# Setup stage of a four-layer graph-attention kernel: adjacency and feature loading, empty-row detection, and where the first layer waits for its features

A Trainium2 kernel in raw Bass, reviewed for correctness before it was run.

## The reference

~~~python
import numpy as np
import jax
import jax.numpy as jnp
def _softmax(x, axis=-1):
    return jax.nn.softmax(x, axis=axis)
def _gelu(x):
    return jax.nn.gelu(x, approximate=True)
def _silu(x):
    return jax.nn.silu(x)
def _sigmoid(x):
    return jax.nn.sigmoid(x)
def _layernorm(x, axis=-1, eps=1e-5):
    m = jnp.mean(x, axis=axis, keepdims=True)
    v = jnp.var(x, axis=axis, keepdims=True)
    return (x - m) / jnp.sqrt(v + eps)
def _scatter_add(tgt, idx, src, axis=0):
    return tgt.at[idx].add(src)
def _segment_sum(src, seg, n):
    return jax.ops.segment_sum(src, seg, n)
kernel_name = 'mk_adj_preln_d4_adj_128_61317d'
def setup_inputs(seed: int = 0):
    np.random.seed(seed)
    _w = jnp.asarray
    def _rec_inputs():
        import jax
        import jax.numpy as jnp
        _gk = jax.random.key(seed)
        x = -0.0005207 + 1.001 * jax.random.normal(jax.random.fold_in(_gk, 1), (16, 1024, 128), jnp.float32)
        _a = jax.random.bernoulli(jax.random.fold_in(_gk, 2), 0.03125, (1024, 1024))
        adj = _a.astype(jnp.int32)
        return x, adj
    x, adj = _rec_inputs()
    def _L0_gnn_setup():
        import jax, jax.numpy as jnp
        import numpy as np
        NEG_BIG = -9000000000000000.0
        LEAKY_SLOPE = 0.2
        key = jax.random.key(seed)
        k1, k2, k3, k4 = jax.random.split(key, 4)
        B, N, F_in, F_out = (8, 2048, 128, 128)
        h = jax.random.normal(k1, (B, N, F_in), dtype=jnp.float32)
        adj = jax.random.randint(k2, (N, N), 0, 2).astype(jnp.int32)
        W = jax.random.normal(k3, (F_in, F_out), dtype=jnp.float32) * 0.05
        a = jax.random.normal(k4, (2 * F_out,), dtype=jnp.float32) * 0.05
        return {'h': h, 'adj': adj, 'W': W, 'a': a}
    _L0_gnn_all = _L0_gnn_setup()
    _L0_gnn_in = {k: v for k, v in _L0_gnn_all.items() if k in ('W', 'a', )}
    del _L0_gnn_all
    def _L1_gnn_setup():
        import jax, jax.numpy as jnp
        import numpy as np
        NEG_BIG = -9000000000000000.0
        ALPHA = 0.2
        key = jax.random.key(seed)
        k = jax.random.split(key, 6)
        B, N, D, H = (1, 4096, 128, 8)
        x = jax.random.normal(k[0], (B, N, D), dtype=jnp.float32)
        adj = jax.random.randint(k[1], (N, N), 0, 2, dtype=jnp.int32)
        W = jax.random.normal(k[2], (H, D, D), dtype=jnp.float32) * 0.1
        a = jax.random.normal(k[3], (H, 2 * D, 1), dtype=jnp.float32) * 0.1
        avg_w = jax.random.normal(k[4], (1, H), dtype=jnp.float32) * 0.3
        avg_b = jax.random.normal(k[5], (1,), dtype=jnp.float32) * 0.1
        return {'x': x, 'adj': adj, 'W': W, 'a': a, 'avg_w': avg_w, 'avg_b': avg_b}
    _L1_gnn_all = _L1_gnn_setup()
    _L1_gnn_in = {k: v for k, v in _L1_gnn_all.items() if k in ('W', 'a', 'avg_w', 'avg_b', )}
    del _L1_gnn_all
    def _L2_gnn_setup():
        import jax, jax.numpy as jnp
        import numpy as np
        NEG_BIG = -9000000000000000.0
        key = jax.random.key(seed)
        k1, k2, k3, k4 = jax.random.split(key, 4)
        B, N, C, D = (8, 2048, 128, 128)
        x = jax.random.normal(k1, (B, N, C), dtype=jnp.float32)
        adj = jax.random.randint(k2, (N, N), 0, 2, dtype=jnp.int32)
        W = jax.random.normal(k3, (D, C), dtype=jnp.float32) * (1.0 / np.sqrt(C))
        a = jax.random.normal(k4, (1, 2 * D), dtype=jnp.float32) * (1.0 / np.sqrt(2 * D))
        return {'x': x, 'adj': adj, 'W': W, 'a': a}
    _L2_gnn_all = _L2_gnn_setup()
    _L2_gnn_in = {k: v for k, v in _L2_gnn_all.items() if k in ('W', 'a', )}
    del _L2_gnn_all
    def _L3_gnn_setup():
        import jax, jax.numpy as jnp
        import numpy as np
        B, N, F_IN, F_OUT = (8, 2048, 128, 128)
        key = jax.random.key(seed)
        k1, k2, k3, k4 = jax.random.split(key, 4)
        x = jax.random.normal(k1, (B, N, F_IN), dtype=jnp.float32)
        adj = jax.random.randint(k2, (N, N), 0, 2, dtype=jnp.int32)
        W = jax.random.normal(k3, (F_OUT, F_IN), dtype=jnp.float32) * 0.05
        a = jax.random.normal(k4, (2 * F_OUT, 1), dtype=jnp.float32) * 0.05
        return {'x': x, 'adj': adj, 'W': W, 'a': a}
    _L3_gnn_all = _L3_gnn_setup()
    _L3_gnn_in = {k: v for k, v in _L3_gnn_all.items() if k in ('W', 'a', )}
    del _L3_gnn_all
    return {
        "x": x,
        "adj": adj,
        "L0_gnn_W": _L0_gnn_in["W"],
        "L0_gnn_a": _L0_gnn_in["a"],
        "L1_gnn_W": _L1_gnn_in["W"],
        "L1_gnn_a": _L1_gnn_in["a"],
        "L1_gnn_avg_w": _L1_gnn_in["avg_w"],
        "L1_gnn_avg_b": _L1_gnn_in["avg_b"],
        "L2_gnn_W": _L2_gnn_in["W"],
        "L2_gnn_a": _L2_gnn_in["a"],
        "L3_gnn_W": _L3_gnn_in["W"],
        "L3_gnn_a": _L3_gnn_in["a"],
    }
def reference(x, adj, L0_gnn_W, L0_gnn_a, L1_gnn_W, L1_gnn_a, L1_gnn_avg_w, L1_gnn_avg_b, L2_gnn_W, L2_gnn_a, L3_gnn_W, L3_gnn_a):
    import jax
    import jax.numpy as jnp
    def _L0_gnn_ref(h, adj, W, a):
        import jax, jax.numpy as jnp
        import numpy as np
        NEG_BIG = -9000000000000000.0
        LEAKY_SLOPE = 0.2
        Wh = jnp.einsum('bnf,fo->bno', h, W)
        F_out = Wh.shape[-1]
        a_src, a_dst = (a[:F_out], a[F_out:])
        s_src = jnp.einsum('bnf,f->bn', Wh, a_src)
        s_dst = jnp.einsum('bnf,f->bn', Wh, a_dst)
        e = jax.nn.leaky_relu(s_src[:, :, None] + s_dst[:, None, :], negative_slope=LEAKY_SLOPE)
        masked = jnp.where(adj[None, :, :] > 0, e, NEG_BIG)
        attention = jax.nn.softmax(masked, axis=-1)
        h_prime = jnp.einsum('bij,bjf->bif', attention, Wh)
        return h_prime
    def _L1_gnn_ref(x, adj, W, a, avg_w, avg_b):
        import jax, jax.numpy as jnp
        import numpy as np
        NEG_BIG = -9000000000000000.0
        ALPHA = 0.2
        D = W.shape[-1]
        hW = jnp.einsum('bnd,hde->hbne', x, W)
        a1 = a[:, :D, 0]
        a2 = a[:, D:, 0]
        s1 = jnp.einsum('hbnd,hd->hbn', hW, a1)
        s2 = jnp.einsum('hbnd,hd->hbn', hW, a2)
        e = s1[..., :, None] + s2[..., None, :]
        e = jax.nn.leaky_relu(e, ALPHA)
        e = jax.nn.softmax(e, axis=-1)
        att = jnp.where(adj > 0, e, jnp.float32(NEG_BIG))
        out_h = jax.nn.sigmoid(jnp.einsum('hbnm,hbmd->hbnd', att, hW))
        out = jnp.einsum('hbnd,h->bnd', out_h, avg_w[0]) + avg_b[0]
        return out
    def _L2_gnn_ref(x, adj, W, a):
        import jax, jax.numpy as jnp
        import numpy as np
        NEG_BIG = -9000000000000000.0
        Wh = jnp.einsum('bnc,dc->bnd', x, W)
        D = Wh.shape[-1]
        a1, a2 = (a[0, :D], a[0, D:])
        f1 = Wh @ a1
        f2 = Wh @ a2
        e = jax.nn.leaky_relu(f1[:, :, None] + f2[:, None, :], negative_slope=0.2)
        e = jnp.where(adj[None] > 0, e, NEG_BIG)
        attention = jax.nn.softmax(e, axis=-1)
        h_prime = jnp.einsum('bij,bjd->bid', attention, Wh)
        return jax.nn.elu(h_prime)
    def _L3_gnn_ref(x, adj, W, a):
        import jax, jax.numpy as jnp
        import numpy as np
        B, N, F_IN, F_OUT = (8, 2048, 128, 128)
        h = jnp.einsum('bni,oi->bno', x, W)
        fo = W.shape[0]
        a_src = a[:fo, 0]
        a_dst = a[fo:, 0]
        s = jnp.einsum('bnf,f->bn', h, a_src)
        d = jnp.einsum('bnf,f->bn', h, a_dst)
        e = s[:, :, None] + d[:, None, :]
        e = jnp.where(e > 0, e, 0.2 * e)
        e = jnp.where(adj[None, :, :] == 0, jnp.float32(-1000000000.0), e)
        attention = jax.nn.softmax(e, axis=-1)
        return jnp.einsum('bij,bjf->bif', attention, h)
    h = jnp.maximum(_layernorm(x, axis=-1), 0.0)
    x = x + _L0_gnn_ref(h, adj, L0_gnn_W, L0_gnn_a)
    h = jnp.maximum(_layernorm(x, axis=-1), 0.0)
    x = x + _L1_gnn_ref(h, adj, L1_gnn_W, L1_gnn_a, L1_gnn_avg_w, L1_gnn_avg_b)
    h = jnp.maximum(_layernorm(x, axis=-1), 0.0)
    x = x + _L2_gnn_ref(h, adj, L2_gnn_W, L2_gnn_a)
    h = jnp.maximum(_layernorm(x, axis=-1), 0.0)
    x = x + _L3_gnn_ref(h, adj, L3_gnn_W, L3_gnn_a)
    return x
_drawn_inputs = setup_inputs
def setup_inputs(seed=0):
    import zlib
    import numpy as np
    out = dict(_drawn_inputs(seed))
    spreads = {}
    factors = {'L3_gnn_a': 8.0}
    for name, (base, spread) in spreads.items():
        noise = np.random.default_rng([zlib.crc32(name.encode()), seed]).standard_normal(out[name].shape)
        drawn = base * np.exp(spread * noise) if base else spread * noise
        out[name] = jnp.asarray(drawn.astype(out[name].dtype))
    for name, factor in factors.items():
        out[name] = (out[name] * factor).astype(out[name].dtype)
    return out
~~~

## The kernel before

This version passed the check below.

Parts that the change does not touch are left out, as marked.

~~~python
from contextlib import ExitStack
import concourse.bass as bass
from concourse import mybir
FP32 = mybir.dt.float32
BF16 = mybir.dt.bfloat16
INT32 = mybir.dt.int32
UINT8 = mybir.dt.uint8
ALU = mybir.AluOpType
ACT = mybir.ActivationFunctionType
AX_X = mybir.AxisListType.X
REDUCE_MAX = bass.bass_isa.ReduceOp.max
B = 16
N = 1024
D = 128
P = 128
T = N // P
H = 8
HALF = 512
RING = 4
EPS = 1e-5
SLOPE = 0.2
NEG_BIG = -9.0e15
RISE = 1.0 - SLOPE
SHIFT = 20.0
T_MAX = 93.0
Q_MAX = 105.0
W_ROW = {0: 0, 2: 1, 3: 2}
W_HEADS = 3
def wait_for(eng, sem, value):
    if isinstance(value, int) and value <= 0:
        return
    eng.wait_ge(sem, value)
def wait_alone(eng, passed, sem, value):
    wait_for(eng, sem, value)
    if not isinstance(value, int):
        eng.sem_inc(passed, 1)
class Shared:
    pass
def setup(nc, g, ins):
    x_h, adj_h, w_in_h, w_out_h, a_h, avg_w_h, avg_b_h = ins
    with ExitStack() as ctx:
        def sb(name, shape, dt):
            return ctx.enter_context(nc.sbuf_tensor(name, shape, dt))
        def sem(name):
            return ctx.enter_context(nc.semaphore(name))
        adj_rows = sb("adj_rows", [P, 4, N], INT32)
        mask_rows = sb("mask_rows", [P, 2, 2, N], BF16)
        w_out = sb("w_out", [P, W_HEADS + H, D], FP32)
        a_cols = sb("a_cols", [P, W_HEADS + H, 2], FP32)
        row_max = sb("row_max", [P, 2, T], FP32)
        ident_bf = sb("ident_bf", [P, P], BF16)
        mask_ps = ctx.enter_context(nc.psum_tensor("mask_ps", [P, 4, N], BF16))
        wa_ps = ctx.enter_context(nc.psum_tensor("wa_ps", [P, HALF], FP32))
        adj_in = [sem(f"adj_in{i}") for i in range(4)]
        w_loaded, x_loaded = sem("w_loaded"), sem("x_loaded")
        ident_zero, ident_made, sel_zero, sel_made = sem("ident_zero"), sem("ident_made"), sem("sel_zero"), sem("sel_made")
        masks_made, masks_turned, mask1_copied, mask3_copied = (
            sem("masks_made"), sem("masks_turned"), sem("mask1_copied"), sem("mask3_copied"))
        wa_done, wa_copied, row_max_done, ident_bf_made = sem("wa_done"), sem("wa_copied"), sem("row_max_done"), sem("ident_bf_made")
        block = ctx.enter_context(nc.Block())
        @block.sync
        def _(sp):
            for it in range(T):
                if it >= 4:
                    sp.wait_ge(masks_made, it - 3)
                sp.dma_start(adj_rows[:, it % 4, :], adj_h[it * P:(it + 1) * P, :]).then_inc(adj_in[it % 4], 16)
            sp.wait_ge(x_loaded, 64)
        @block.scalar
        def _(act):
            act.dma_start(w_out[:], w_out_h).then_inc(w_loaded, 16)
            act.dma_start(a_cols[:], a_h).then_inc(w_loaded, 16)
            act.dma_start(g.w_in[:], w_in_h).then_inc(w_loaded, 16)
            act.dma_start(g.avg_w[:], avg_w_h).then_inc(w_loaded, 16)
            act.dma_start(g.avg_b[:], avg_b_h).then_inc(w_loaded, 16)
            for c in range(4):
                act.dma_start(g.x[:, 4 * c:4 * c + 4, :, :],
                              x_h[4 * c:4 * c + 4].rearrange("b (t p) d -> p b t d", p=P)).then_inc(x_loaded, 16)
            for it in range(T):
                act.wait_ge(masks_turned, 2 * it + 1)
                nc.scalar.activation(g.mask_gt[:, :, it * P:(it + 1) * P],
                                     mask_ps[:, (2 * it) % 4, :].rearrange("p (t i) -> p t i", t=T),
                                     ACT.Copy).then_inc(mask1_copied, 1)
        @block.gpsimd
        def _(pool):
            nc.gpsimd.memset(g.ident[:], 0.0).then_inc(ident_zero, 1)
            pool.wait_ge(ident_zero, 1)
            nc.gpsimd.affine_select(out=g.ident[:], in_=g.ident[:], compare_op=ALU.not_equal, fill=1.0, base=0,
                                    pattern=[[-1, P]], channel_multiplier=1).then_inc(ident_made, 1)
            nc.gpsimd.memset(g.sel[:], 0.0).then_inc(sel_zero, 1)
            pool.wait_ge(sel_zero, 1)
            for part in range(3):
                nc.gpsimd.affine_select(out=g.sel[:], in_=g.sel[:], compare_op=ALU.not_equal, fill=1.0,
                                        base=-32 * part, pattern=[[-1, H], [0, P]],
                                        channel_multiplier=1).then_inc(sel_made, 1)
                pool.wait_ge(sel_made, part + 1)
            nc.gpsimd.memset(g.minus_half[:], -0.5)
            nc.gpsimd.memset(g.bias_up[:], SHIFT)
            nc.gpsimd.memset(g.bias_down[:], -SHIFT)
            nc.gpsimd.memset(g.bias_r[:], RISE * T_MAX - SHIFT)
        def copy_mask3(dve, it):
            dve.wait_ge(masks_turned, 2 * it + 2)
            nc.vector.tensor_copy(g.mask_ne[:, :, it * P:(it + 1) * P],
                                  mask_ps[:, (2 * it + 1) % 4, :].rearrange("p (t i) -> p t i", t=T)
                                  ).then_inc(mask3_copied, 1)
        @block.vector
        def _(dve):
            dve.wait_ge(ident_made, 1)
            nc.vector.tensor_copy(ident_bf[:], g.ident[:]).then_inc(ident_bf_made, 1)
            for it in range(T):
                dve.wait_ge(adj_in[it % 4], 16 * (it // 4 + 1))
                if it >= 2:
                    dve.wait_ge(masks_turned, 2 * (it - 1))
                rows = adj_rows[:, it % 4, :]
                nc.vector.tensor_reduce(row_max[:, 0, it:it + 1], rows, AX_X, ALU.max)
                nc.vector.tensor_reduce(row_max[:, 1, it:it + 1], rows, AX_X, ALU.max,
                                        apply_absolute_value=True).then_inc(row_max_done, 1)
                nc.vector.tensor_scalar(mask_rows[:, it % 2, 0, :], rows, 0.0, None, ALU.is_gt)
                nc.vector.tensor_scalar(mask_rows[:, it % 2, 1, :], rows, 0.0, None,
                                        ALU.not_equal).then_inc(masks_made, 1)
                if it >= 1:
                    copy_mask3(dve, it - 1)
            copy_mask3(dve, T - 1)
            dve.wait_ge(row_max_done, T)
            nc.vector.tensor_scalar(g.empty_gt[:], row_max[:, 0, :], 0.0, None, ALU.is_le)
            nc.vector.tensor_scalar(g.empty_ne[:], row_max[:, 1, :], 0.0, None, ALU.is_le)
            dve.wait_ge(wa_done, 1)
            nc.vector.tensor_copy(g.wa[:], wa_ps[:, 0:2 * (W_HEADS + H)].rearrange("p (l t) -> p l t", t=2))
            nc.vector.tensor_copy(g.wa_heads[:], wa_ps[:, 2 * W_HEADS:2 * (W_HEADS + H)]
                                  .rearrange("p (h t) -> p t h", t=2)).then_inc(wa_copied, 1)
            dve.wait_ge(wa_copied, 1)
            dve.wait_ge(w_loaded, 80)
            nc.vector.tensor_scalar(g.half_w[:], g.avg_w[:], 0.5, None, ALU.mult).then_inc(wa_copied, 1)
            dve.wait_ge(wa_copied, 2)
            nc.vector.tensor_reduce(g.half_sum[:], g.half_w[:], AX_X, ALU.add).then_inc(wa_copied, 1)
            dve.wait_ge(wa_copied, 3)
            nc.vector.tensor_tensor(g.base1[:], g.half_sum[:], g.avg_b[:], ALU.add)
        @block.tensor
        def _(pe):
            pe.wait_ge(ident_bf_made, 1)
            for it in range(T):
                pe.wait_ge(masks_made, it + 1)
                for kind in range(2):
                    if it >= 2:
                        pe.wait_ge((mask1_copied, mask3_copied)[kind], it - 1)
                    for jt in range(T):
                        last = nc.tensor.transpose(mask_ps[:, (2 * it + kind) % 4, jt * P:(jt + 1) * P],
                                                   mask_rows[:, it % 2, kind, jt * P:(jt + 1) * P], ident_bf[:])
                    last.then_inc(masks_turned, 1)
            pe.wait_ge(w_loaded, 80)
            for row in range(W_HEADS + H):
                last = nc.tensor.matmul(wa_ps[:, 2 * row:2 * row + 2], w_out[:, row, :], a_cols[:, row, :],
                                        start=True, stop=True)
            last.then_inc(wa_done, 1)
def masked_semaphores(nc, ctx):
    names = ["stats", "moments", "var_ready", "rstd", "shift_ready", "h_ready", "turned", "ht_ready", "cols_done",
             "cols_read", "dmax_ready", "drop_ready", "args_ready", "u_ready", "q_ready", "r_col_ready", "row_done",
             "r_ready", "v_done", "v_ready", "tile_ready", "tile_used", "empty_ready", "addend_ready", "den_ready",
             "recip_ready", "acc_read", "low_ready", "elu_exp", "elu_less", "x_done"]
    return {n: ctx.enter_context(nc.semaphore("m_" + n)) for n in names}
class MaskedLayer:
    def __init__(self, g, layer, order):
        self.mask = g.mask_ne if layer == 3 else g.mask_gt
        self.empty = g.empty_ne if layer == 3 else g.empty_gt
        self.elu = layer == 2
        self.after_elu = layer == 3
        self.w = g.w_in[:, W_ROW[layer], :]
        self.wa = g.wa[:, W_ROW[layer], :]
        self.done = B * order
        self.addends = {0: 0, 2: B, 3: B}[layer]
        self.before = self.after = None
def masked_layers(nc, g, s, layers, out_h):
    V1 = D + 1
    for one, two in zip(layers, layers[1:]):
        one.after, two.before = two, one
    any_elu = any(la.elu for la in layers)
    with ExitStack() as ctx:
        def sb(name, shape, dt=FP32):
            return ctx.enter_context(nc.sbuf_tensor(f"{name}_m{layers[0].done}", shape, dt))
        stats, mom = sb("stats", [P, T, 6]), sb("mom", [P, T, 2])
        var_eps, rstd = sb("var_eps", [P, T]), sb("rstd", [P, T])
        minus_mean, shift = sb("minus_mean", [P, T]), sb("shift", [P, T])
        h = sb("h", [P, T, D])
        h_t = sb("h_t", [P, 2, N])
        h_sum = sb("h_sum", [P, 2])
        cols = sb("cols", [P, 2, T, 2])
        mean_v = sb("mean_v", [P, 2, D])
        dmax1, dmax = sb("dmax1", [P, 1]), sb("dmax", [P, 2])
        drop, rise, top = sb("drop", [P, 2, T]), sb("rise", [P, 2, T]), sb("top", [P, 2, T])
        q, r_col = sb("q", [P, 2, T]), sb("r_col", [P, 2, T])
        r_row = sb("r_row", [P, 2, N])
        v = sb("v", [P, 2, T, V1])
        tiles = sb("tiles", [P, RING, N])
        spread = sb("spread", [P, T, D])
# ... lines 194 to 197 left out
        ps = ctx.enter_context(nc.psum_tensor(f"ps_m{layers[0].done}", [P, 8, HALF], FP32))
        aux = ps[:, 6:8, :]
        out_done = ctx.enter_context(nc.semaphore(f"out_done{layers[0].done}"))
# ... lines 201 to 204 left out
            return ap.rearrange("p (a n) -> p a n", a=2)
        def moved(la, b, by):
            if isinstance(b, int) and not 0 <= b + by < B:
                other = la.after if by > 0 else la.before
                return other and (other, (b + by) % B)
            return la, b + by
        def steps(eng, step):
            for la in layers:
                step(la, 0, 0)
                step(la, 1, 1)
                with eng.Fori(0, (B - 4) // 2) as j:
                    step(la, 2 * j + 2, 0)
                    step(la, 2 * j + 3, 1)
                step(la, B - 2, 0)
                step(la, B - 1, 1)
        def begin(f, by):
            def call(la, b, par):
                at = moved(la, b, by)
                if at:
                    f(*at, (par + by) % 2)
            return call
        block = ctx.enter_context(nc.Block())
        first = layers[0]
        @block.vector
        def _(dve):
            def moments(la, b, par):
                n = la.done + b
                if la.after_elu:
                    wait_for(dve, s["x_done"], b + 1)
                wait_for(dve, s["shift_ready"], n)
                for it in range(T):
                    last = nc.vector.bn_stats(stats[:, it, :], g.x[:, b, it, :])
                last.then_inc(s["stats"], 1)
                wait_alone(dve, g.dve_passed, s["stats"], n + 1)
                for it in range(T):
                    last = nc.vector.bn_aggr(mom[:, it, :], stats[:, it, :])
                last.then_inc(s["moments"], 1)
                dve.wait_ge(s["moments"], n + 1)
                nc.vector.tensor_scalar(minus_mean[:], mom[:, :, 0], -1.0, None, ALU.mult)
                nc.vector.tensor_scalar(var_eps[:], mom[:, :, 1], EPS, None, ALU.add).then_inc(s["var_ready"], 1)
            def read_cols(la, b, par):
                n = la.done + b
                dve.wait_ge(s["cols_done"], n + 1)
                wait_for(dve, s["empty_ready"], n - 1)
                ps_cols = aux[:, 0, 0:2 * T].rearrange("p (t c) -> p t c", c=2)
                nc.vector.tensor_reduce(dmax1[:], aux[:, 0, 0:2 * T].rearrange("p (t c) -> p c t", c=2)[:, 1, :],
                                        AX_X, ALU.max)
                nc.vector.tensor_copy(cols[:, par], ps_cols)
                nc.vector.tensor_scalar(mean_v[:, par, :], aux[:, 1, 0:D], 1.0 / N, None,
                                        ALU.mult).then_inc(s["cols_read"], 1)
            def exponents(la, b, par):
                n = la.done + b
                dve.wait_ge(s["dmax_ready"], n + 1)
                wait_for(dve, s["r_col_ready"], n - 1)
                nc.vector.tensor_scalar(drop[:, par, :], cols[:, par, :, 1], dmax[:, par:par + 1], None,
                                        ALU.subtract).then_inc(s["drop_ready"], 1)
                nc.vector.tensor_scalar(top[:, par, :], cols[:, par, :, 0], dmax[:, par:par + 1], T_MAX, ALU.add,
# ... lines 262 to 265 left out
            def tile(la, b, par, k):
# ... lines 267 to 271 left out
                nc.vector.scalar_tensor_tensor(tiles[:, k % RING, :], r_row[:, par, :], q[:, par, k:k + 1],
                                               la.mask[:, k, :], ALU.max, ALU.mult).then_inc(s["tile_ready"], 1)
            def finish(la, b, par):
                n = la.done + b
# ... lines 276 to 284 left out
                if la.elu:
                    dve.wait_ge(s["empty_ready"], n + 1)
                else:
                    dve.wait_ge(s["addend_ready"], la.addends + b + 1)
                for it in range(T):
                    dst = y[:, it, :] if la.elu else g.x[:, b, it, :]
                    last = nc.vector.scalar_tensor_tensor(dst, acc(par, it, 0, D), recip[:, it:it + 1],
                                                          addend[:, par, it, :], ALU.mult, ALU.add)
                last.then_inc(s["acc_read"], 1)
                if la.elu:
                    dve.wait_ge(s["acc_read"], n + 1)
                    wait_for(dve, s["elu_exp"], b)
                    nc.vector.tensor_scalar(low[:], y[:], 0.0, None, ALU.min)
                    nc.vector.scalar_tensor_tensor(g.x[:, b], y[:], 0.0, g.x[:, b], ALU.max,
                                                   ALU.add).then_inc(s["low_ready"], 1)
            def step(la, b, par):
# ... lines 301 to 317 left out
        def _(act):
# ... lines 319 to 326 left out
            def copy_ht(la, b, par):
                n = la.done + b
                act.wait_ge(s["turned"], n + 1)
                wait_for(act, s["v_done"], n - 1)
                nc.scalar.activation(halves(h_t[:, par, :]), aux, ACT.Copy,
                                     accum_out=h_sum[:, par:par + 1]).then_inc(s["ht_ready"], 1)
            def exps(la, b, par):
# ... lines 334 to 342 left out
            def copy_row(la, b, par):
                n = la.done + b
                act.wait_ge(s["row_done"], n + 1)
                nc.scalar.activation(halves(r_row[:, par, :]), aux, ACT.Copy).then_inc(s["r_ready"], 1)
            def values(la, b, par):
                n = la.done + b
                act.wait_ge(s["v_done"], n + 1)
                act.wait_ge(s["u_ready"], n + 1)
                for jt in range(T):
                    last = nc.scalar.activation(v[:, par, jt, 0:D], aux[:, jt // 4, (jt % 4) * D:(jt % 4 + 1) * D],
                                                ACT.Copy, scale=v[:, par, jt, D:V1])
                last.then_inc(s["v_ready"], 1)
            def elu_exp(la, b, par):
# ... lines 356 to 377 left out
        def _(pool):
# ... lines 379 to 390 left out
            def make_addend(la, b, par):
                n = la.done + b
                wait_alone(pool, g.pool_passed, s["acc_read"], n - 1)
                dst = addend[:, par] if la.elu else spread[:]
                if not la.elu:
                    wait_alone(pool, g.pool_passed, s["addend_ready"], la.addends + b)
# ... lines 397 to 405 left out
            def elu_add(la, b, par):
                if not la.elu:
                    return
                wait_alone(pool, g.pool_passed, s["elu_exp"], b + 1)
                nc.gpsimd.tensor_scalar(ex[:], ex[:], -1.0, None, ALU.add).then_inc(s["elu_less"], 1)
                wait_alone(pool, g.pool_passed, s["elu_less"], b + 1)
                nc.gpsimd.tensor_tensor(g.x[:, b], g.x[:, b], ex[:], ALU.add).then_inc(s["x_done"], 1)
# ... lines 413 to 424 left out
        def _(pe):
            def turn(la, b, par):
                n = la.done + b
                pe.wait_ge(s["h_ready"], n + 1)
                if isinstance(b, int) and b == 0 and la is first:
                    pass
                else:
                    pe.wait_ge(s["v_ready"], n)
                for it in range(T):
# ... lines 434 to 436 left out
            def score_cols(la, b, par):
                n = la.done + b
                pe.wait_ge(s["ht_ready"], n + 1)
                for jt in range(T):
                    nc.tensor.matmul(aux[:, 0, 2 * jt:2 * jt + 2], h_t[:, par, jt * P:(jt + 1) * P], la.wa,
                                     start=True, stop=True)
                nc.tensor.matmul(aux[:, 1, 0:D], h_sum[:, par:par + 1].to_broadcast([P, P]), la.w,
                                 start=True, stop=True).then_inc(s["cols_done"], 1)
            def source_row(la, b, par):
                n = la.done + b
# ... lines 447 to 488 left out
        if out_h is not None:
            last_layer = layers[-1]
            @block.sync
            def _(sp):
                out_v = out_h.rearrange("b (t p) d -> p b t d", p=P)
                with sp.Fori(0, B) as b:
                    sp.wait_ge(s["acc_read"], last_layer.done + b + 1)
                    sp.dma_start(out_v[:, b], g.x[:, b]).then_inc(out_done, 16)
                sp.wait_ge(out_done, 16 * B)
def head_layer(nc, g):
    with ExitStack() as ctx:
        def sb(name, shape, dt=FP32):
            return ctx.enter_context(nc.sbuf_tensor(name + "_l1", shape, dt))
        def sem(name):
            return ctx.enter_context(nc.semaphore("h_" + name))
# ... lines 504 to 518 left out
        U, Q, R, MINUS_Q, C = range(5)
# ... lines 520 to 533 left out
        ps = ctx.enter_context(nc.psum_tensor("ps_l1", [P, 8, HALF], FP32))
# ... lines 535 to 574 left out
        def _(dve):
            def moments(b):
# ... lines 577 to 583 left out
                dve.wait_ge(moments_done, b + 1)
                nc.vector.tensor_scalar(var_eps[:], mom[:, :, 1], EPS, None, ALU.add).then_inc(var_ready, 1)
            def norm(b):
                wait_for(dve, turned, b)
# ... lines 588 to 600 left out
            def exponents(b):
# ... lines 602 to 612 left out
                nc.vector.tensor_scalar(args[:, 0], args[:, 0], SHIFT, None, ALU.add)
                nc.vector.tensor_scalar(args[:, 1:3], args[:, 1:3], -SHIFT, None, ALU.add).then_inc(args_ready, 1)
            def split_weights(b):
                dve.wait_ge(exps_ready, b + 1)
# ... lines 617 to 630 left out
            def split_rows(b):
# ... lines 632 to 638 left out
                hi = row_part[0:2 * H, :].rearrange("p (a n) -> p a n", a=2)
                nc.vector.tensor_copy(hi, rows).then_inc(hi_ready, 1)
                dve.wait_ge(hi_ready, b + 1)
                nc.vector.tensor_tensor(row_rest.rearrange("p (a n) -> p a n", a=2), rows, hi,
# ... lines 643 to 666 left out
            def tile(m, par, k):
# ... lines 668 to 670 left out
                nc.vector.scalar_tensor_tensor(tiles[:, k % RING, :], r_row[:, par, :], head_cols[:, par, Q, k:k + 1],
                                               g.mask_gt[:, k, :], ALU.max, ALU.mult).then_inc(tile_ready, 1)
            def finish(m, par):
                dve.wait_ge(sign_used, T * (m + 1))
                nc.vector.tensor_reduce(sums[:].rearrange("p t c -> p (t c)"),
                                        sums_ps.rearrange("p (t w) -> p t w", w=3), AX_X, ALU.add).then_inc(sums_read, 1)
                dve.wait_ge(sums_read, m + 1)
                nc.vector.scalar_tensor_tensor(high[:], sums[:, 0:T, 0], sums[:, T, 0:1], head_cols[:, par, R, :],
# ... lines 679 to 684 left out
                dve.wait_ge(recip_ready, m + 1)
                nc.vector.tensor_scalar(scale[:], recip[:], -2.0, None, ALU.mult).then_inc(scale_ready, 1)
                dve.wait_ge(scale_ready, m + 1)
                dve.wait_ge(tile_used, T * (m + 1))
# ... lines 689 to 733 left out
        def _(act):
# ... lines 735 to 742 left out
            def move_mid(b):
                act.wait_ge(mid_ready, b + 1)
                wait_for(act, src_done, 2 * H * b)
                if isinstance(b, int) and b == 0:
                    act.wait_ge(part_zero, 1)
                nc.scalar.activation(row_part[32:32 + 2 * H, :], row_mid, ACT.Copy).then_inc(mid_moved, 1)
            def off_rows(b, half):
                act.wait_ge(off_done, 2 * b + half + 1)
# ... lines 751 to 763 left out
            def off_values(m, par):
                act.wait_ge(offv_done, m + 1)
                wait_for(act, z_ready, m - 1)
                nc.scalar.activation(off[:, par].rearrange("p (a t) d -> p a (t d)", a=2), aux_a,
                                     ACT.Copy).then_inc(offv_read, 1)
            def signs(m, par, k):
                if k == 0:
# ... lines 771 to 777 left out
            def step(b, h, par, first=False, last=False, shared=False):
                m = H * b + h
                last_head = shared and par == 1
                for k in range(T):
# ... lines 782 to 798 left out
                    if k == (7 if last_head else 4) and not first:
                        tanh(m - 1, 1 - par)
                if shared and par == 0:
                    relu_h(b + 1)
            relu_h(0)
# ... lines 804 to 814 left out
        def _(pool):
            def split_h(b):
                wait_alone(pool, g.pool_passed, normed, b + 1)
                wait_alone(pool, g.pool_passed, off_done, 2 * b)
                wait_alone(pool, g.pool_passed, rows_ready, b)
                nc.gpsimd.tensor_scalar(h_part[:, 0], hn[:], 0.0, None, ALU.max)
                nc.gpsimd.tensor_scalar(h_rest[:], hn[:], 0.0, None, ALU.max).then_inc(relu_ready, 1)
                wait_alone(pool, g.pool_passed, relu_ready, b + 1)
                nc.gpsimd.tensor_tensor(h_rest[:], h_rest[:], h_part[:, 0], ALU.subtract).then_inc(rest1, 1)
# ... lines 824 to 843 left out
            def step(b, h, par, first=False, last=False, shared=False):
                m = H * b + h
                if shared and par == 0:
                    inverse_root(b + 1)
                    split_h(b + 1)
                if not first:
                    if isinstance(h, int) and h == 0:
                        weigh(b - 1, H - 1, m - 1, 1 - par)
                    else:
                        weigh(b, h - 1, m - 1, 1 - par)
                if shared and par == 0:
                    add_base(b + 1)
                    reduce_max(b + 1)
# ... lines 857 to 866 left out
        def _(pe):
# ... lines 868 to 874 left out
            def score_cols(b):
                pe.wait_ge(h_ready, b + 1)
                wait_for(pe, src_read, 2 * H * b)
                for jt in range(T):
                    last = nc.tensor.matmul(aux_b[:, 2 * H * jt:2 * H * (jt + 1)], h_t[:, jt * P:(jt + 1) * P],
                                            g.wa_heads[:].rearrange("p c h -> p (c h)"), start=True, stop=True)
                last.then_inc(cols_done, 1)
            def score_rows(b):
                pe.wait_ge(h_ready, b + 1)
                for half in range(2):
                    last = nc.tensor.matmul(aux_a[0:2 * H, half, :], g.wa_heads[:].rearrange("p c h -> p (c h)"),
                                            h_t[:, half * HALF:(half + 1) * HALF], start=True, stop=True)
                last.then_inc(rows_done, 1)
            def off_sums(b, half):
                if half == 0:
                    pe.wait_ge(parts_ready, b + 1)
                    pe.wait_ge(off_mask_ready, 1)
                    pe.wait_ge(cols_read, b + 1)
                else:
                    pe.wait_ge(off_ready, 2 * b + 1)
                for jt in range(T):
                    for part in range(3):
                        last = nc.tensor.matmul(aux_b, h_part[:, part, jt, :],
                                                mask_off[:, jt, half * HALF:(half + 1) * HALF],
                                                start=(jt == 0 and part == 0), stop=(jt == T - 1 and part == 2))
                last.then_inc(off_done, 1)
            def source(b, h, m, half, new_batch):
                if half == 1:
                    pe.wait_ge(src_read, 2 * m + 1)
                elif new_batch:
                    pe.wait_ge(off_ready, 2 * b + 2)
                    pe.wait_ge(rows_ready, b + 1)
                    pe.wait_ge(mid_moved, b + 1)
                else:
                    pe.wait_ge(src_read, 2 * m)
                nc.tensor.matmul(aux_b, g.sel[0:96, bass.ds(h, 1), :].rearrange("k o p -> k (o p)"),
                                 row_part[:, half * HALF:(half + 1) * HALF], start=True,
                                 stop=True).then_inc(src_done, 1)
            def values(b, h, m, new_batch):
                if new_batch:
                    pe.wait_ge(rest_ready, b + 1)
                else:
                    pe.wait_ge(offv_read, m)
                wh = g.w_in[:, bass.ds(h + W_HEADS, 1), :].rearrange("p o d -> p (o d)")
                for jt in range(T):
                    last = nc.tensor.matmul(aux_a[:, jt // 4, (jt % 4) * D:(jt % 4 + 1) * D],
                                            h_t[:, jt * P:(jt + 1) * P], wh, start=True, stop=True)
                last.then_inc(v_done, 1)
            def off_values(b, h, m):
                pe.wait_ge(v_ready, m + 1)
                wh = g.w_in[:, bass.ds(h + W_HEADS, 1), :].rearrange("p o d -> p (o d)")
                for it in range(T):
                    last = nc.tensor.matmul(aux_a[:, it // 4, (it % 4) * D:(it % 4 + 1) * D],
                                            off_t[:, it * P:(it + 1) * P], wh, start=True, stop=True)
                last.then_inc(offv_done, 1)
            def sign_sums(m, par, k):
                if k == 0:
                    pe.wait_ge(head_ready, m + 1)
                    wait_for(pe, sums_read, m)
                    if isinstance(m, int) and m == 0:
                        pe.wait_ge(ones_ready, 1)
                    for jt in range(T):
                        nc.tensor.matmul(sums_ps[:, 6 * T:6 * T + 6], ones[:],
                                         head_part[:, par, jt].rearrange("p c w -> p (c w)"),
                                         start=(jt == 0), stop=(jt == T - 1), skip_group_check=True)
                pe.wait_ge(sign_ready, T * m + k + 1)
                for it in range(T):
                    last = nc.tensor.matmul(sums_ps[:, 6 * it:6 * it + 6], sign[:, k, it * P:(it + 1) * P],
                                            head_part[:, par, k].rearrange("p c w -> p (c w)"),
                                            start=False, stop=(k == T - 1), skip_group_check=True)
                last.then_inc(sign_used, 1)
            def products(m, par, k):
# ... lines 947 to 950 left out
                for it in range(T):
                    last = nc.tensor.matmul(ps[:, 2 * par + it // 4, (it % 4) * D:(it % 4 + 1) * D],
                                            tiles[:, k % RING, it * P:(it + 1) * P], v[:, par, k, :],
                                            start=(k == 0 and it % 4 == 0), stop=(k == T - 1), skip_group_check=True)
                last.then_inc(tile_used, 1)
            def step(b, h, par, first=False, last=False, shared=False):
                m = H * b + h
                b1, h1 = following(b, h)
                last_head = shared and par == 1
                for k in range(T):
                    products(m, par, k)
# ... lines 962 to 968 left out
                    if not last:
                        if k == (5 if last_head else 2):
                            source(b1, h1, m + 1, 0, last_head)
                            values(b1, h1, m + 1, last_head)
                        if k == (6 if last_head else 3):
                            source(b1, h1, m + 1, 1, last_head)
                        if k == (7 if last_head else 4):
                            off_values(b1, h1, m + 1)
                    if k >= 2:
                        for j in ((0,), (1,), (2, 3), (4,), (5, 6), (7,))[k - 2]:
                            sign_sums(m, par, j)
                    if shared and par == 0:
                        if k == 6:
                            turn(b + 1)
# ... lines 983 to 987 left out
            off_sums(0, 0)
            off_sums(0, 1)
            source(0, 0, 0, 0, True)
            source(0, 0, 0, 1, True)
            values(0, 0, 0, True)
            off_values(0, 0, 0)
            all_maps(pe, step)
def gat_stack(nc, x_h, adj_h, w_in_h, w_out_h, a_h, avg_w_h, avg_b_h, out_h):
    with ExitStack() as ctx:
        def sb(name, shape, dt=FP32):
            return ctx.enter_context(nc.sbuf_tensor(name, shape, dt))
        g = Shared()
        g.x = sb("x_all", [P, B, T, D])
        g.mask_gt = sb("mask_gt", [P, T, N], BF16)
        g.mask_ne = sb("mask_ne", [P, T, N], UINT8)
        g.w_in = sb("w_in", [P, W_HEADS + H, D])
        g.wa = sb("wa", [P, W_HEADS + H, 2])
        g.wa_heads = sb("wa_heads", [P, 2, H])
        g.ident = sb("ident", [P, P])
        g.sel = sb("sel", [P, H, P], BF16)
        g.empty_gt, g.empty_ne = sb("empty_gt", [P, T]), sb("empty_ne", [P, T])
        g.avg_w, g.avg_b = sb("avg_w", [P, H]), sb("avg_b", [P, 1])
        g.half_w, g.half_sum, g.base1 = sb("half_w", [P, H]), sb("half_sum", [P, 1]), sb("base1", [P, 1])
        g.minus_half = sb("minus_half", [P, T])
        g.bias_up, g.bias_down, g.bias_r = sb("bias_up", [P, 1]), sb("bias_down", [P, 1]), sb("bias_r", [P, 1])
        g.pool_passed = ctx.enter_context(nc.semaphore("pool_passed"))
        g.dve_passed = ctx.enter_context(nc.semaphore("dve_passed"))
        setup(nc, g, (x_h, adj_h, w_in_h, w_out_h, a_h, avg_w_h, avg_b_h))
        s = masked_semaphores(nc, ctx)
        masked_layers(nc, g, s, [MaskedLayer(g, 0, 0)], None)
        head_layer(nc, g)
        masked_layers(nc, g, s, [MaskedLayer(g, 2, 1), MaskedLayer(g, 3, 2)], out_h)
def kernel(x, adj, L0_gnn_W, L0_gnn_a, L1_gnn_W, L1_gnn_a, L1_gnn_avg_w, L1_gnn_avg_b, L2_gnn_W, L2_gnn_a,
           L3_gnn_W, L3_gnn_a):
    import numpy as np
    import concourse.bacc as bacc
    from concourse.bass_utils import run_bass_kernel_spmd
    w0, w1, w2, w3 = (np.asarray(w) for w in (L0_gnn_W, L1_gnn_W, L2_gnn_W, L3_gnn_W))
    w_in = np.concatenate([w0[:, None], w2.T[:, None], w3.T[:, None], w1.transpose(1, 0, 2)], axis=1)
    w_out = np.concatenate([w0.T[:, None], w2[:, None], w3[:, None], w1.transpose(2, 0, 1)], axis=1)
    a = np.stack([np.asarray(v).reshape(2, 128).T for v in (L0_gnn_a, L2_gnn_a, L3_gnn_a)]
                 + [np.asarray(L1_gnn_a)[h].reshape(2, 128).T for h in range(8)], axis=1)
    arrays = {
        "x_in": np.asarray(x), "adj_in": np.asarray(adj), "w_in_in": w_in, "w_out_in": w_out, "a_in": a,
        "avg_w_in": np.broadcast_to(np.asarray(L1_gnn_avg_w).reshape(1, 8), (128, 8)),
        "avg_b_in": np.broadcast_to(np.asarray(L1_gnn_avg_b).reshape(1, 1), (128, 1)),
    }
    arrays = {k: np.ascontiguousarray(v) for k, v in arrays.items()}
    nc = bacc.Bacc("TRN2", target_bir_lowering=False, num_devices=1)
    aps = [nc.dram_tensor(k, v.shape, mybir.dt.from_np(v.dtype), kind="ExternalInput").ap() for k, v in arrays.items()]
    out = nc.dram_tensor("out", (16, 1024, 128), FP32, kind="ExternalOutput").ap()
    gat_stack(nc, *aps, out)
    r = run_bass_kernel_spmd(nc, [arrays], core_ids=[0])
    return r.results[0]["out"]
~~~

## The change

The change shortens the setup stage. All eight adjacency row blocks get their own buffer and semaphore, so the loads start at once, and the feature loads follow on the same queue without holding up the end of setup. Empty rows are now found by summing the 0/1 masks on the Scalar engine through `accum_out`, which takes two max reductions per row block off the Vector engine. Layer 0 waits for the first four batches when it starts, and for the other twelve just before its steady loop.

~~~diff
--- before.py
+++ after.py
@@ -42,41 +42,43 @@
         def sb(name, shape, dt):
             return ctx.enter_context(nc.sbuf_tensor(name, shape, dt))
         def sem(name):
             return ctx.enter_context(nc.semaphore(name))
-        adj_rows = sb("adj_rows", [P, 4, N], INT32)
+        adj_rows = sb("adj_rows", [P, T, N], INT32)
         mask_rows = sb("mask_rows", [P, 2, 2, N], BF16)
         w_out = sb("w_out", [P, W_HEADS + H, D], FP32)
         a_cols = sb("a_cols", [P, W_HEADS + H, 2], FP32)
-        row_max = sb("row_max", [P, 2, T], FP32)
+        row_count = sb("row_count", [P, 2, T], FP32)
+        counted = sb("counted", [P, N], BF16)
         ident_bf = sb("ident_bf", [P, P], BF16)
         mask_ps = ctx.enter_context(nc.psum_tensor("mask_ps", [P, 4, N], BF16))
         wa_ps = ctx.enter_context(nc.psum_tensor("wa_ps", [P, HALF], FP32))
-        adj_in = [sem(f"adj_in{i}") for i in range(4)]
-        w_loaded, x_loaded = sem("w_loaded"), sem("x_loaded")
+        adj_in = [sem(f"adj_in{i}") for i in range(T)]
+        w_loaded = sem("w_loaded")
         ident_zero, ident_made, sel_zero, sel_made = sem("ident_zero"), sem("ident_made"), sem("sel_zero"), sem("sel_made")
         masks_made, masks_turned, mask1_copied, mask3_copied = (
             sem("masks_made"), sem("masks_turned"), sem("mask1_copied"), sem("mask3_copied"))
-        wa_done, wa_copied, row_max_done, ident_bf_made = sem("wa_done"), sem("wa_copied"), sem("row_max_done"), sem("ident_bf_made")
+        wa_done, wa_copied, rows_counted, ident_bf_made = sem("wa_done"), sem("wa_copied"), sem("rows_counted"), sem("ident_bf_made")
         block = ctx.enter_context(nc.Block())
         @block.sync
         def _(sp):
             for it in range(T):
-                if it >= 4:
-                    sp.wait_ge(masks_made, it - 3)
-                sp.dma_start(adj_rows[:, it % 4, :], adj_h[it * P:(it + 1) * P, :]).then_inc(adj_in[it % 4], 16)
-            sp.wait_ge(x_loaded, 64)
+                sp.dma_start(adj_rows[:, it, :], adj_h[it * P:(it + 1) * P, :]).then_inc(adj_in[it], 16)
+            for c in range(4):
+                sp.dma_start(g.x[:, 4 * c:4 * c + 4, :, :], x_h[4 * c:4 * c + 4].rearrange("b (t p) d -> p b t d", p=P)
+                             ).then_inc(g.x_first if c == 0 else g.x_rest, 16)
         @block.scalar
         def _(act):
             act.dma_start(w_out[:], w_out_h).then_inc(w_loaded, 16)
             act.dma_start(a_cols[:], a_h).then_inc(w_loaded, 16)
             act.dma_start(g.w_in[:], w_in_h).then_inc(w_loaded, 16)
             act.dma_start(g.avg_w[:], avg_w_h).then_inc(w_loaded, 16)
             act.dma_start(g.avg_b[:], avg_b_h).then_inc(w_loaded, 16)
-            for c in range(4):
-                act.dma_start(g.x[:, 4 * c:4 * c + 4, :, :],
-                              x_h[4 * c:4 * c + 4].rearrange("b (t p) d -> p b t d", p=P)).then_inc(x_loaded, 16)
             for it in range(T):
+                act.wait_ge(masks_made, it + 1)
+                for kind in range(2):
+                    nc.scalar.activation(counted[:], mask_rows[:, it % 2, kind, :], ACT.Copy,
+                                         accum_out=row_count[:, kind, it:it + 1]).then_inc(rows_counted, 1)
                 act.wait_ge(masks_turned, 2 * it + 1)
                 nc.scalar.activation(g.mask_gt[:, :, it * P:(it + 1) * P],
                                      mask_ps[:, (2 * it) % 4, :].rearrange("p (t i) -> p t i", t=T),
                                      ACT.Copy).then_inc(mask1_copied, 1)
@@ -106,24 +108,22 @@
         def _(dve):
             dve.wait_ge(ident_made, 1)
             nc.vector.tensor_copy(ident_bf[:], g.ident[:]).then_inc(ident_bf_made, 1)
             for it in range(T):
-                dve.wait_ge(adj_in[it % 4], 16 * (it // 4 + 1))
+                dve.wait_ge(adj_in[it], 16)
                 if it >= 2:
                     dve.wait_ge(masks_turned, 2 * (it - 1))
-                rows = adj_rows[:, it % 4, :]
-                nc.vector.tensor_reduce(row_max[:, 0, it:it + 1], rows, AX_X, ALU.max)
-                nc.vector.tensor_reduce(row_max[:, 1, it:it + 1], rows, AX_X, ALU.max,
-                                        apply_absolute_value=True).then_inc(row_max_done, 1)
+                    dve.wait_ge(rows_counted, 2 * (it - 1))
+                rows = adj_rows[:, it, :]
                 nc.vector.tensor_scalar(mask_rows[:, it % 2, 0, :], rows, 0.0, None, ALU.is_gt)
                 nc.vector.tensor_scalar(mask_rows[:, it % 2, 1, :], rows, 0.0, None,
                                         ALU.not_equal).then_inc(masks_made, 1)
                 if it >= 1:
                     copy_mask3(dve, it - 1)
             copy_mask3(dve, T - 1)
-            dve.wait_ge(row_max_done, T)
-            nc.vector.tensor_scalar(g.empty_gt[:], row_max[:, 0, :], 0.0, None, ALU.is_le)
-            nc.vector.tensor_scalar(g.empty_ne[:], row_max[:, 1, :], 0.0, None, ALU.is_le)
+            dve.wait_ge(rows_counted, 2 * T)
+            nc.vector.tensor_scalar(g.empty_gt[:], row_count[:, 0, :], 0.0, None, ALU.is_le)
+            nc.vector.tensor_scalar(g.empty_ne[:], row_count[:, 1, :], 0.0, None, ALU.is_le)
             dve.wait_ge(wa_done, 1)
             nc.vector.tensor_copy(g.wa[:], wa_ps[:, 0:2 * (W_HEADS + H)].rearrange("p (l t) -> p l t", t=2))
             nc.vector.tensor_copy(g.wa_heads[:], wa_ps[:, 2 * W_HEADS:2 * (W_HEADS + H)]
                                   .rearrange("p (h t) -> p t h", t=2)).then_inc(wa_copied, 1)
@@ -162,8 +162,9 @@
         self.mask = g.mask_ne if layer == 3 else g.mask_gt
         self.empty = g.empty_ne if layer == 3 else g.empty_gt
         self.elu = layer == 2
         self.after_elu = layer == 3
+        self.loads_x = layer == 0
         self.w = g.w_in[:, W_ROW[layer], :]
         self.wa = g.wa[:, W_ROW[layer], :]
         self.done = B * order
         self.addends = {0: 0, 2: B, 3: B}[layer]
@@ -228,8 +229,12 @@
         @block.vector
         def _(dve):
             def moments(la, b, par):
                 n = la.done + b
+                if isinstance(b, int) and la.loads_x and b < 4:
+                    dve.wait_ge(g.x_first, 16)
+                    if b == 3:
+                        dve.wait_ge(g.x_rest, 3 * 16)
                 if la.after_elu:
                     wait_for(dve, s["x_done"], b + 1)
                 wait_for(dve, s["shift_ready"], n)
                 for it in range(T):
@@ -1011,8 +1016,9 @@
         g.minus_half = sb("minus_half", [P, T])
         g.bias_up, g.bias_down, g.bias_r = sb("bias_up", [P, 1]), sb("bias_down", [P, 1]), sb("bias_r", [P, 1])
         g.pool_passed = ctx.enter_context(nc.semaphore("pool_passed"))
         g.dve_passed = ctx.enter_context(nc.semaphore("dve_passed"))
+        g.x_first, g.x_rest = ctx.enter_context(nc.semaphore("x_first")), ctx.enter_context(nc.semaphore("x_rest"))
         setup(nc, g, (x_h, adj_h, w_in_h, w_out_h, a_h, avg_w_h, avg_b_h))
         s = masked_semaphores(nc, ctx)
         masked_layers(nc, g, s, [MaskedLayer(g, 0, 0)], None)
         head_layer(nc, g)
~~~

## The check

The check is the build for the chip, then a run in the instruction-level simulator with its race detector on. The run must end, and the outputs must be finite and agree with the reference within bounds. The ways it can end:

A. it passes
B. a data race: two accesses to the same memory (SBUF, PSUM or DRAM) that nothing orders, a PSUM bank conflict among them
C. a semaphore race: a wait that different increments can meet, or an increment or clear that is not ordered with a wait and can change what the wait sees
D. deadlock or hang: instructions wait on each other for ever, whether the build finds the cycle, the simulator stops, or the run times out
E. NaN or inf turns up in an output or on the way
F. wrong values: finite, but they differ from the reference by more than the check allows
G. a read of memory that was never written or still holds another tile's data, or an access out of bounds
H. the build refuses the kernel: no space, an operand or instruction that the hardware rules do not allow, or a check of the builder such as low-precision accumulation
I. the chip stops the program with an error

## The review, before the run

**Feature loads that outlive setup.** SP writes `g.x` in four DMAs and no longer ends with `sp.wait_ge(x_loaded, 64)`. `g.x`, `g.x_first` and `g.x_rest` belong to `gat_stack`, so neither the memory nor the semaphores are recycled when setup closes.

Chunk 0 holds batches 0 to 3 and gives `x_first` 16. Chunks 1 to 3 give `x_rest` 48 in total. The waits are for 16 and `3 * 16`, the full totals, so no partial mix of DMA completions can satisfy them.

**Where the wait sits.** The guard runs only when `isinstance(b, int)`, and `x_rest` only when `b == 3`. `moments` must therefore be called with the Python integer 3 before any loop trip reaches batch 4.

`steps` peels batches 0 and 1, then loops over 2 to 13. If `moments` runs two batches ahead, the integers are 0, 1 (prologue), 2 and 3 (steps 0 and 1), and the loop covers 4 to 15. That fits exactly. If it ran only one ahead, batch 3 would be a loop register, `x_rest` would never be waited for, and batches 4 to 15 would race.

The call is in the omitted lines. Peeling two steps at each end, with `moved` handling general offsets, points to a lead of two, since a lead of one would need only one step peeled. This is the place that deserves the least trust.

Other readers of `g.x[:, b]` (normalisation, addend, `finish`) appear to follow `moments(b)` through its semaphore chain. Layers 2 and 3 start much later, after the same engine has passed these waits.

**`mask_rows`, two slots.** DVE writes; PE and now ACT read after `masks_made >= it + 1`. The increment is on the second mask write, and the first precedes it on DVE.

Reuse at trip `it` waits for `masks_turned >= 2 * (it - 1)` and `rows_counted >= 2 * (it - 1)`. Both cover trips 0 to `it - 2`, the previous user of the slot.

**`counted`.** Two ACT activations in a row write this scratch tile with no wait between them, and nobody reads it. The Trainium skill's PSUM page calls the ScalarE queue strict FIFO, so the two writes land in order. A detector that demanded a semaphore even here would object; the existing code already relies on in-order completion, with one increment covering several earlier writes.

**`row_count`.** ACT writes one column per activation. DVE reads after `rows_counted >= 2 * T` = 16, and ACT makes exactly 16 increments. `copy_ht` already uses `accum_out` into an unwritten column and signals PE through the same instruction, so overwriting and completion are established.

**Deadlock.** DVE trip `it` needs counts and transposes of trip `it - 2`. ACT count `it` needs masks `it` and its own copy `it - 1`, which needs transpose `it - 1`. PE trip `it` needs masks `it` and copies `it - 2`. Every dependency points to the same or an earlier trip, and the same-trip chain runs masks, transpose, copy, so there is no cycle.

**`adj_rows`.** There are eight slots and eight semaphores, each written once and waited for once at 16. No slot is reused, so dropping SP's `masks_made` wait is safe. DVE has waited for all eight before setup's space is released.

**Space.** `adj_rows` is 8 × 1024 × 4 = 32 KiB per partition. Setup totals about 48 KiB and the globals about 97 KiB, under the roughly 208 KiB usable. PSUM allocation is unchanged.

**Numerics.** The masks are 0 or 1, and sums up to 1024 in an FP32 accumulator are exact. `is_le 0.0` on the count equals the old test on the maximum, for both `> 0` and `!= 0`. The bf16 `counted` output does not feed the result.

**DMA shape.** The feature access pattern is the same as before, only issued from SP: 512-byte runs, about 256 descriptors per engine and chunk, far below the limit.

Chances: A 0.77, B 0.12, C 0.03, D 0.02, E 0.01, F 0.01, G 0.02, H 0.02, I 0.00.

Forecast: A

## The result

The version failed with a data race.

~~~text
RaceCondition: Single-core race (core 0)
WRITE(counted) without proper synchronization with prior op WRITE(counted) which is Activation instruction #6, but this WRITE is only synchronized with Activation instructions through #0.
Prior Instruction I-72 : ACT Activation wait:S[masks_made]>=1 out=[dt.bfloat16@counted_set:[[1024, 128], [1, 1024]], dt.float32@row_count_set:[[16, 128], [1, 1]]] in=[dt.bfloat16@mask_rows_set:[[4096, 128], [1, 1024]], 0, 1, 0] func=ActivationFunctionType.Copy  update:S[rows_counted]++1
Current Instruction I-73 : ACT Activation out=[dt.bfloat16@counted_set:[[1024, 128], [1, 1024]], dt.float32@row_count_set+8:[[16, 128], [1, 1]]] in=[dt.bfloat16@mask_rows_set+1024:[[4096, 128], [1, 1024]], 0, 1, 0] func=ActivationFunctionType.Copy  update:S[rows_counted]++1
~~~

## The repair

A later version passed the same check. Against the failing version:

~~~diff
--- before.py
+++ after.py
@@ -42,19 +42,19 @@
         def sb(name, shape, dt):
             return ctx.enter_context(nc.sbuf_tensor(name, shape, dt))
         def sem(name):
             return ctx.enter_context(nc.semaphore(name))
         adj_rows = sb("adj_rows", [P, T, N], INT32)
         mask_rows = sb("mask_rows", [P, 2, 2, N], BF16)
         w_out = sb("w_out", [P, W_HEADS + H, D], FP32)
         a_cols = sb("a_cols", [P, W_HEADS + H, 2], FP32)
         row_count = sb("row_count", [P, 2, T], FP32)
-        counted = sb("counted", [P, N], BF16)
+        counted = sb("counted", [P, 4, N], BF16)
         ident_bf = sb("ident_bf", [P, P], BF16)
         mask_ps = ctx.enter_context(nc.psum_tensor("mask_ps", [P, 4, N], BF16))
         wa_ps = ctx.enter_context(nc.psum_tensor("wa_ps", [P, HALF], FP32))
         adj_in = [sem(f"adj_in{i}") for i in range(T)]
         w_loaded = sem("w_loaded")
         ident_zero, ident_made, sel_zero, sel_made = sem("ident_zero"), sem("ident_made"), sem("sel_zero"), sem("sel_made")
         masks_made, masks_turned, mask1_copied, mask3_copied = (
             sem("masks_made"), sem("masks_turned"), sem("mask1_copied"), sem("mask3_copied"))
         wa_done, wa_copied, rows_counted, ident_bf_made = sem("wa_done"), sem("wa_copied"), sem("rows_counted"), sem("ident_bf_made")
@@ -70,19 +70,21 @@
         def _(act):
             act.dma_start(w_out[:], w_out_h).then_inc(w_loaded, 16)
             act.dma_start(a_cols[:], a_h).then_inc(w_loaded, 16)
             act.dma_start(g.w_in[:], w_in_h).then_inc(w_loaded, 16)
             act.dma_start(g.avg_w[:], avg_w_h).then_inc(w_loaded, 16)
             act.dma_start(g.avg_b[:], avg_b_h).then_inc(w_loaded, 16)
             for it in range(T):
                 act.wait_ge(masks_made, it + 1)
                 for kind in range(2):
-                    nc.scalar.activation(counted[:], mask_rows[:, it % 2, kind, :], ACT.Copy,
+                    if it >= 2:
+                        act.wait_ge(rows_counted, 2 * it + kind - 3)
+                    nc.scalar.activation(counted[:, (2 * it + kind) % 4], mask_rows[:, it % 2, kind, :], ACT.Copy,
                                          accum_out=row_count[:, kind, it:it + 1]).then_inc(rows_counted, 1)
                 act.wait_ge(masks_turned, 2 * it + 1)
                 nc.scalar.activation(g.mask_gt[:, :, it * P:(it + 1) * P],
                                      mask_ps[:, (2 * it) % 4, :].rearrange("p (t i) -> p t i", t=T),
                                      ACT.Copy).then_inc(mask1_copied, 1)
         @block.gpsimd
         def _(pool):
             nc.gpsimd.memset(g.ident[:], 0.0).then_inc(ident_zero, 1)
             pool.wait_ge(ident_zero, 1)
~~~

## Which parts matter

Each of these was run through the same check:

- only the part of the repair at lines 51 to 51 (from `counted = sb("counted", [P, N], BF16)`) of the failing version: was refused by the build ("AssertionError: activation free size mismatch: AP[0] has 4096 elements per partition, AP[1] has 1024 elements per partition /   line 1045, in kernel: gat_stack(nc, *aps, out) /   line 1021, in gat_stack: setup(nc, g, (x_h, adj_h, w_in_h, w_out_h, a_h, avg_w_h, avg_b_h))")
- only the part of the repair at lines 79 to 79 (from `nc.scalar.activation(counted[:], mask_rows[:, it % 2, kind, :], ACT.Co`) of the failing version: was refused by the build ("AssertionError: activation free size mismatch: AP[0] has 1 elements per partition, AP[1] has 1024 elements per partition /   line 1047, in kernel: gat_stack(nc, *aps, out) /   line 1023, in gat_stack: setup(nc, g, (x_h, adj_h, w_in_h, w_out_h, a_h, avg_w_h, avg_b_h))")

## Why

The fault is the new scratch tile `counted = sb("counted", [P, N], BF16)`. It has one slot, and every counting activation writes all of it through `nc.scalar.activation(counted[:], mask_rows[:, it % 2, kind, :], ACT.Copy,`. Only `accum_out` is wanted from that instruction, but the full-size output is still a write to memory.

The two instructions in the message can be counted out. I-72 carries `wait:S[masks_made]>=1` and writes `row_count` at offset 0, which is trip 0, kind 0. I-73 carries no wait, writes `row_count_set+8` and reads `mask_rows_set+1024`, which is trip 0, kind 1. Both write the same 1024 elements per partition of `counted`.

Each increments `rows_counted`, but in this version ACT never waits on `rows_counted`; only DVE does. Nothing therefore tells ACT that I-72 has finished before I-73 writes. The checker does not take program order on ACT as completion, and it reports two unordered overlapping writes.

The other outputs of the pair do not overlap, because the `row_count` columns differ.

The fault is not limited to that pair. At trip 1, kind 0, ACT waits for `masks_made` to reach 2. DVE makes that increment without any `rows_counted` wait, because that wait starts at `it >= 2`. In later trips the chain through DVE covers only counting activations 0 to 2·it − 3, so the activation just before is always uncovered. By this count, waiting only between the two kinds of one trip would not be enough.

The repair gives `counted` four slots, chosen by `(2 * it + kind) % 4`. Number the activations a = 2·it + kind. Activations 0 to 3 then write four different slots and need no order among themselves. From `it >= 2`, the line `act.wait_ge(rows_counted, 2 * it + kind - 3)` waits for a − 3 increments, which means activations 0 to a − 4 are done. Activation a − 4 is the previous user of the slot. The first such wait is for 1, at trip 2, kind 0; the last is for 12, at trip 7, kind 1.

This orders every reuse properly, so the race is removed and not hidden. The ordered data is still dead: no line reads `counted`.

The runs of parts do not separate slots from waits. The allocation alone and the activation line alone were each refused with `activation free size mismatch`, since the shape and the index must change together. The second run's traceback lines stand two lower (1047 against 1045), which fits the two wait lines having come with it.

By hand, the explicit wait looks redundant once there are four slots. `masks_made >= it + 1` follows DVE's `dve.wait_ge(rows_counted, 2 * (it - 1))`, which already covers activations up to 2·it − 3, and the largest a − 4 in that trip is 2·it − 3. Four slots without the wait was not run, so whether the checker accepts that chain is unsettled.

A smaller repair keeps one slot and puts `act.wait_ge(rows_counted, 2 * it + kind)` before each counting activation, with 0 skipped. This is not run. It would make each counting activation after the first wait for the previous one to finish.

The rest of the change is unrelated: the eight `adj_rows` buffers, the feature loads on SP, the `x_first` and `x_rest` waits and the `is_le` tests on counts. The repair leaves them as they were, and the repaired version passed.

## On a chip

Harm from this race is unlikely on a chip: by the code no instruction reads `counted`, and the `row_count` columns that matter are disjoint, so the order of the two writes cannot reach an output. This rests on the code alone; no hardware run is shown.

## The review in hindsight

The review named the exact pair and then closed it: "the two writes land in order. A detector that demanded a semaphore even here would object". It gave B 0.12 and forecast A.

The step that went wrong is taking "strict FIFO" as the ordering that two writes to the same bytes need under this check. FIFO is about the queue. The Trainium skill's page "ScalarE: Activation LUTs" states that back-to-back activations overlap by about 93 ns.

The support offered, "one increment covering several earlier writes", was not a matching case. In `moments`, for example, those writes go to disjoint slices such as `stats[:, it, :]`, and one increment tells a later waiter about all of them. It says nothing about two writes to the same bytes.

The printed code showed the stricter convention. In setup, Pool rewrites `g.ident` only after `pool.wait_ge(ident_zero, 1)` and rewrites `g.sel` with `pool.wait_ge(sel_made, part + 1)` after every pass, all on one engine. `counted` was the new buffer without such a wait.

The place given least trust, the lead of `moments`, was sound under the check: the repaired version passes with it unchanged. The counts for `mask_rows`, `rows_counted`, `adj_rows` and the feature semaphores also held.

## What to carry to other kernels

In semaphore-level code, count a discarded output as a real write: when an instruction is used only for its `accum_out`, the writes to its main output tile still have to be kept apart or ordered. With R slots, write number a must be ordered after any reads of its slot's earlier contents and after write a − R; check that for the first trips too, where guards such as `if it >= 2` are off.
